# Two-layer transformer over a batch, software-pipelined across sequences

A Trainium2 kernel in raw Bass, and a series of changes to it. Each change is traced through the code, then its result is given.

Each body `i` works on several sequences at once: attention `a0` on sequences `i + 1` and `i`, the expert FFN `f0` on `i` and `i - 1`, attention `a1` on `i - 2` and `i - 3`, and the final FFN `f1` on `i - 3` and `i - 4`. TensorE computes projections, scores and products into PSUM; ScalarE takes exponentials, logarithms, Silu and copies. VectorE does splits, maxima, normalisation, residuals and quantisation, GpSimd does masking and layer-norm scaling, and the sync queue moves rows and stores results. The PSUM slots `SC[0]`, `SC[1]`, `OT`, `MA` and `MB` are reused by several stages in every body. In the bodies, ordering between engines comes from explicit semaphore waits whose targets `count` derives from the sequence number.

## The inputs

The reference program's inputs, by name, type and shape:

~~~text
L0_attn_x: float32 [32, 256, 128]
L0_attn_W_qkv: float32 [16, 128, 24]
L0_attn_b_qkv: float32 [16, 24]
L0_attn_W_proj: float32 [128, 128]
L0_attn_b_proj: float32 [128]
L0_ffn_Wg: float32 [8, 128, 128]
L0_ffn_Wu: float32 [8, 128, 128]
L0_ffn_Wd: float32 [8, 128, 128]
L0_ffn_Wr: float32 [128, 8]
L0_ffn_temperature: float32 [1]
L1_attn_Wq: float32 [128, 128]
L1_attn_Wk: float32 [128, 128]
L1_attn_Wv: float32 [128, 128]
L1_attn_Wo: float32 [128, 128]
L1_attn_alibi_slopes: float32 [16]
L1_attn_power: float32 [1]
L1_ffn_w_gate: float32 [352, 128]
L1_ffn_w_up: float32 [352, 128]
L1_ffn_w_down: float32 [128, 352]
~~~

## The kernel

This version passes the check below. Parts that the changes do not touch are left out, as marked.

~~~python
import itertools
from contextlib import ExitStack
import numpy as np
import concourse.bass as bass
from concourse import mybir
FP32 = mybir.dt.float32
BF16 = mybir.dt.bfloat16
INT32 = mybir.dt.int32
ALU = mybir.AluOpType
ACT = mybir.ActivationFunctionType
AX = mybir.AxisListType
P = 128
T = 256
D = 128
TT = T // P
H, DH = 16, 8
PAIRS = H // 2
BLK = P + T
E, HID = 8, 128
FH = 352
FP = 88
FC = [128, 128, 96]
QB = 16
LN_EPS = 1e-5
PROB_EPS = 1e-6
NEG = -1e30
TERMS = [(0, 0), (0, 1), (1, 0), (1, 1), (0, 2), (2, 0)]
QK_ROWS = len(TERMS) * DH
K_ROWS = 96
VW = 32
CENTER = float(1.0 / np.e)
LOWER = float(0.5 - np.log(4.0 / 3.0))
UPPER = 0.5
ROUND = 1.5 * 2.0 ** 22
A1_SCALE = 16.0 / DH ** 0.5
G_MASKED = float((np.float32(-10000.0) / np.float32(10001.0) + np.float32(1.0)) * np.float32(0.5))
LEAD, LAG = 2, 4
RING0, RING1, RRING = 4, 4, 2
GH = P // VW
GROUPS = H // GH
HEADS_AT = ((0, 0), (1, 1), (1, 1), (1, 1), (1, 1), (1, 1), (1, 2), (2, 1))
QUANT_FIRST = 4
GATE_UP_AT = ((3, 0), (3, 1), (4, 0), (4, 1))
ROUTE_AT = ((5, 0), (5, 1), (7, 1))
HIDDEN_AT = ((6, 0), (6, 1), (7, 0))
class Steps:
    def __init__(self, eng, sem, per_seq, n):
        self.eng, self.sem, self.per_seq, self.n, self.k = eng, sem, per_seq, n, 0
    def mark(self, ins):
        ins.then_inc(self.sem, 1)
        self.k += 1
    def wait(self):
        self.eng.wait_ge(self.sem, self.n * self.per_seq + self.k)
    def close(self):
        assert self.k == self.per_seq, (self.sem, self.k, self.per_seq)
def build(nc, B, x, wq0, wk0, wv0, bq0, bk0, bv0, wo0, bo0, wg, wu, wd, wr, temp,
          wq1, wk1, wv1, wo1, slopes, power, fg, fu, fd, out):
    ctx = ExitStack()
    with ctx:
        def sb(name, shape, dt=FP32):
            return ctx.enter_context(nc.sbuf_tensor(name, shape, dt))
        def ps(name, shape, dt=FP32):
            return ctx.enter_context(nc.psum_tensor(name, shape, dt))
        def sem(name):
            return ctx.enter_context(nc.semaphore(name))
        WQ = {"a0": sb("wq0_sb", [P, D]), "a1": sb("wq1_sb", [P, D])}
        WK = {"a0": sb("wk0_sb", [P, D]), "a1": sb("wk1_sb", [P, D])}
        WV = {"a0": sb("wv0_sb", [P, D]), "a1": sb("wv1_sb", [P, D])}
        WO = {"a0": sb("wo0_sb", [P, D]), "a1": sb("wo1_sb", [P, D])}
# ... lines 70 to 93 left out
        PAIR_COLS = 2 * BLK
# ... lines 95 to 98 left out
        X = [sb("x_in", [P, TT, D]), sb("x_a0", [P, TT, D]), sb("x_f0", [P, TT, D]), sb("x_a1", [P, TT, D])]
# ... lines 100 to 126 left out
        PT = {"a0": pair[0:RING0], "a1": pair[RING0:RING0 + RING1]}
# ... lines 128 to 154 left out
        SC = [ps("sc0", [P, 2, 512]), ps("sc1", [P, 2, 512])]
        OT = ps("ot", [P, 2, 512])
        MA = ps("mm_a", [P, 512])
        MB = ps("mm_b", [P, 512])
        MM = {"a0": MA, "a1": MB}
# ... lines 160 to 221 left out
        def active(n):
            return not isinstance(n, int) or 0 <= n < B
        def count(n, per=1, k=None):
            k = per if k is None else k
            return max(0, min(n * per + k, B * per)) if isinstance(n, int) else n * per + k
        def run_bodies(eng, body):
            first, last = min(LAG + 1, B - LEAD), B - LEAD
            for i in range(-LEAD, first):
                body(i)
            if first < last:
                with eng.Fori(first, last) as i:
                    body(i)
            for i in range(max(first, last), B + LAG):
                body(i)
        def settle(eng):
            eng.sem_inc(settled, 1)
# ... lines 238 to 242 left out
        N_LOADS = len(loads) + 2
        @block.sync
        def _(sp):
            def load_x(n):
                sp.wait_ge(xh_ready[0], count(n - 1))
                settle(sp)
                sp.wait_ge(xb_ready, count(n - 1))
                settle(sp)
                sp.dma_start(X[0][:], x[n].rearrange("(t p) d -> p t d", p=P)).then_inc(x_loaded, 16)
            load_x(0)
            for dst, src in loads:
                sp.dma_start(dst[:], src).then_inc(w_loaded, 16)
            for i, src in enumerate((fg, fu)):
                sp.dma_start(fgu[:, i, :, :], src.rearrange("(c p) k -> p c k", p=FP)).then_inc(w_loaded, 16)
            sp.wait_ge(const_ready, 1)
            sp.dma_start(KS["a0"][QK_ROWS:QK_ROWS + 3], ones3[:]).then_inc(setup_rows, 16)
# ... lines 259 to 268 left out
            def stack(a, n):
                sp.wait_ge(at[a, "parts_ready"], count(n))
                settle(sp)
                sp.wait_ge(at[a, "scored"], count(n - 1, PAIRS))
                settle(sp)
                for t, (i, j) in enumerate(TERMS):
                    r = t * DH
                    sp.dma_start(QS[a][r:r + DH], qkp[a][:, i, 0:T]).then_inc(at[a, "rows_landed"], 16)
                    sp.dma_start(KS[a][r:r + DH], qkp[a][:, j, T:2 * T]).then_inc(at[a, "rows_landed"], 16)
                if a == "a0":
                    sp.dma_start(QS[a][QK_ROWS:QK_ROWS + 3], QS["a1"][K_ROWS - 3:K_ROWS]).then_inc(at[a, "rows_landed"], 16)
            def stack_max(n):
                sp.wait_ge(s_mT, count(n))
                settle(sp)
                sp.dma_start(QS["a0"][QK_ROWS:QK_ROWS + 3], mT[:]).then_inc(s_m_landed, 16)
            def store(n):
                sp.wait_ge(f1_y, count(n))
                settle(sp)
                sp.dma_start(out[n].rearrange("(t p) d -> p t d", p=P), y[:]).then_inc(stored, 16)
# ... lines 288 to 302 left out
        def _(pe):
# ... lines 304 to 317 left out
            def turn_x(i, n, bank):
                pe.wait_ge(xh_ready[i], count(n))
                for t in range(TT):
                    last = turn(bank[:, t * P:(t + 1) * P], xh[i][:, t, :], ident[:])
                last.then_inc(xh_turned[i], 1)
            def make_qk(a, n):
                i = 0 if a == "a0" else 2
                bank = MM[a]
                pe.wait_ge(xT_ready[i], count(n))
                mm(bank[:, 0:P], WQ[a][:], xT[i][:, P:T], start=True, stop=True)
                mm(bank[:, P:T], WQ[a][:], xT[i][:, 0:P], start=True, stop=True)
                mm(bank[:, T:2 * T], WK[a][:], xT[i][:], start=True, stop=True).then_inc(at[a, "qk_made"], 1)
            def make_v(a, n):
                i = 0 if a == "a0" else 2
                pe.wait_ge(at[a, "qk_copied"], count(n, 4))
                if a == "a0":
                    pe.wait_ge(x_ready[1], count(n - 1))
                for t in range(TT):
                    last = mm(MB[:, t * D:(t + 1) * D], xT[i][:, t * P:(t + 1) * P], WV[a][:], start=True, stop=True)
                last.then_inc(at[a, "v_made"], 1)
            def max_scores(n, h):
                q, k, o = QS["a0"], KS["a0"], MA
                if h == 0:
                    pe.wait_ge(at["a0", "rows_landed"], 16 * count(n, 13))
                    pe.wait_ge(at["a0", "qk_copied"], count(n, 4))
                else:
                    pe.wait_ge(s_max_read, count(n, H, h))
                diag = o[:, 0:2 * T].rearrange("p (b k) -> p b k", k=T)[:, :, 0:P]
                mm(diag, identb[:], causal[:, None, :].to_broadcast([P, 2, P]), start=True, stop=False,
                   skip_group_check=True)
                mm(o[:, 0:P], q[:, h, P:T], k[:, h, 0:P], start=False, stop=False, skip_group_check=True)
                last = mm(o[:, P:BLK], q[:, h, 0:P], k[:, h, :], start=False, stop=True, skip_group_check=True)
                last.then_inc(s_max_scored, 1)
            def turn_max(n):
                pe.wait_ge(s_mparts, count(n))
                settle(pe)
                bank = MA[0:3 * H, 0:P].bitcast(BF16)
                for t in range(TT):
                    last = turn(bank[:, t * P:(t + 1) * P], mparts[:, t].rearrange("p c h -> p (c h)"), identb[:])
                last.then_inc(s_m_turned, 1)
            def scores(a, n, p, slot):
                q, k = QS[a], KS[a]
                for j in range(2):
                    h, o = 2 * p + j, SC[slot][:, j]
                    mm(o[:, 0:T], k[:, h, 0:P], q[:, h, :], start=True, stop=True)
                    last = mm(o[:, T:BLK], k[:, h, P:T], q[:, h, 0:P], start=True, stop=True)
                last.then_inc(at[a, "scored"], 1)
            def scores0(n, p):
                if p == 0:
                    pe.wait_ge(s_m_landed, 16 * count(n))
                    pe.wait_ge(s_silu, count(n - 1, 2, 1))
                else:
                    pe.wait_ge(at["a0", "p_exp"], count(n, PAIRS, p))
                scores("a0", n, p, 1)
            def scores1(n, p):
                if p == 0:
                    pe.wait_ge(at["a1", "rows_landed"], 16 * count(n, 12))
                    pe.wait_ge(at["a0", "p_exp"], count(n + 2, PAIRS))
                elif p == 1:
                    pe.wait_ge(x_ready[2], count(n + 1, 2))
                else:
                    pe.wait_ge(s_g, count(n, PAIRS, p - 1))
                scores("a1", n, p, (p + 1) % 2)
            def values(a, n, g):
                if g == 0:
                    pe.wait_ge(at[a, "v_ready"], count(n))
                    pe.wait_ge(at[("a1", "on_ready") if a == "a0" else ("a0", "on_ready")], count(n - 3 if a == "a0" else n + 2))
                pe.wait_ge(at[a, "p_ready"], count(n, PAIRS, 2 * g + 2))
                for t in range(TT):
                    for j in range(GH):
                        h = GH * g + j
                        pt, c = PT[a][(h // 2) % len(PT[a])], VW * j
                        o = OT[c:c + VW, g // 2, (g % 2) * T:(g % 2 + 1) * T]
                        cols, src = (T, pt[:, h % 2, 0:T]) if t == 0 else (P, pt[:, h % 2, T:BLK])
                        last = mm(o[:, 0:cols], V[a][:, t, h, :], src, start=t == 0, stop=t == 1,
                                  tile_position=(0, c))
                last.then_inc(at[a, "p_used"], 1)
            def turn_out(a, n):
                pe.wait_ge(at[a, "ot_copied"], count(n))
                for t in range(TT):
                    for g in range(4):
                        last = turn(OT[:, t, g * P:(g + 1) * P], ots[a][:, g * T + (1 - t) * P:g * T + (2 - t) * P], ident[:])
                last.then_inc(at[a, "ot_turned"], 1)
            def turn_normalised(a, n):
                pe.wait_ge(at[a, "on_ready"], count(n))
                if a == "a0":
                    pe.wait_ge(at["a1", "v_ready"], count(n - 2))
                    pe.wait_ge(x_ready[3], count(n - 3))
                else:
                    pe.wait_ge(at["a1", "v_ready"], count(n + 1))
                for t in range(TT):
                    last = turn(MB[:, t * P:(t + 1) * P], on[a][:, t, :], ident[:])
                last.then_inc(at[a, "on_turned"], 1)
            def project(a, n):
                pe.wait_ge(at[a, "onT_ready"], count(n))
                for t in range(TT):
                    last = mm(MB[:, t * D:(t + 1) * D], onT[a][:, t * P:(t + 1) * P], WO[a][:], start=True, stop=True)
                last.then_inc(at[a, "projected"], 1)
            def route(n):
                pe.wait_ge(xT_ready[1], count(n))
                for t in range(TT):
                    last = mm(MB[:, t * E:(t + 1) * E], xT[1][:, t * P:(t + 1) * P], Wr[:], start=True, stop=True)
                last.then_inc(s_routed, 1)
            def gates(n, half):
                pe.wait_ge(s_g, count(n - 2, PAIRS, PAIRS - 1 + half))
                for e in range(4 * half, 4 * half + 4):
                    o = SC[1 - half][:, (e // 2) % 2, (e % 2) * T:(e % 2 + 1) * T]
                    last = mm(o, Wg[:, e, :], xT[1][:], start=True, stop=True)
                last.then_inc(s_gate, 1)
            def ups(n, u):
                if u < 2:
                    pe.wait_ge(s_silu, count(n, 2))
                else:
                    pe.wait_ge(s_h, count(n, 4, u - 1))
                for e in (2 * u, 2 * u + 1):
                    last = mm(SC[0][:, u % 2, (e % 2) * T:(e % 2 + 1) * T], Wu[:, e, :], xT[1][:], start=True, stop=True)
                last.then_inc(s_up, 1)
            def downs(n, u):
                t, half = u // 2, u % 2
                if u < 2:
                    pe.wait_ge(s_h, count(n, 4, 3 + u))
                else:
                    pe.wait_ge(s_comb, count(n, 4, u - 1))
                for e in range(4 * half, 4 * half + 4):
                    last = mm(SC[0][:, half, (e % 4) * D:(e % 4 + 1) * D], hg[:, e, t * P:(t + 1) * P], Wd[:, e, :],
                              start=True, stop=True)
                last.then_inc(s_down, 1)
            def f1_gate_up(n, k):
                t, g = k // 2, k % 2
                if k == 0:
                    pe.wait_ge(xT_ready[3], count(n))
                else:
                    pe.wait_ge(f1_copied, count(n, 4, k))
                mm(MB[:, 0:FH], xT[3][:, t * P:(t + 1) * P], WguT[:, g, :], start=True, stop=True).then_inc(f1_up, 1)
            def f1_turn(n, t):
                if t == 0:
                    pe.wait_ge(f1_hq, count(n))
                    pe.wait_ge(f1_copied, count(n + 1, 4))
                    pe.wait_ge(s_eneg, count(n + 4))
                else:
                    pe.wait_ge(f1_hT, count(n, 2, 1))
                for c, w in enumerate(FC):
                    last = turn(MB[0:w, c * P:(c + 1) * P], hq[:, t, c * P:c * P + w], ident[:])
                last.then_inc(f1_hturned, 1)
            def f1_project(n):
                pe.wait_ge(f1_hT, count(n, 2))
                for t in range(TT):
                    for c, w in enumerate(FC):
                        last = mm(MB[:, t * D:(t + 1) * D], hqT[0:w, t, c, :], WdT[0:w, c, :], start=(c == 0),
                                  stop=(c == 2))
                last.then_inc(f1_down, 1)
            def between(i, p, j):
                nx, a0, t1, f1 = i + 1, i, i - 3, i - 4
                if active(a0):
                    if (p, j) == (0, 0):
                        turn_normalised("a0", a0)
                    if (p, j) == (0, 1):
                        project("a0", a0)
                    if (p, j) == ROUTE_AT[0]:
                        pe.wait_ge(at["a0", "v_ready"], count(nx))
                        pe.wait_ge(f1_copied, count(t1, 4))
                        turn_x(1, a0, MB)
                    if (p, j) == ROUTE_AT[1]:
                        route(a0)
                if active(nx) and (p, j) == (1, 1):
                    make_v("a0", nx)
                if active(t1):
                    if (p, j) == (2, 1):
                        pe.wait_ge(at["a0", "v_ready"], count(nx))
                        pe.wait_ge(x_ready[1], count(a0))
                        pe.wait_ge(x_ready[3], count(t1))
                        turn_x(3, t1, MB)
                    if (p, j) in GATE_UP_AT:
                        f1_gate_up(t1, GATE_UP_AT.index((p, j)))
                if active(f1):
                    if (p, j) in HIDDEN_AT[:2]:
                        f1_turn(f1, HIDDEN_AT.index((p, j)))
                    if (p, j) == HIDDEN_AT[2]:
                        f1_project(f1)
            def body(i):
# ... lines 498 to 505 left out
                for p in range(PAIRS + 2):
                    if active(a0) and p < PAIRS:
                        scores0(a0, p)
                    if active(f0) and p < 8:
                        ups(f0, p) if p < 4 else downs(f0, p - 4)
                    if p == 0:
                        if active(a1):
                            make_qk("a1", a1)
                    if p == 1:
                        if active(t1):
                            values("a1", t1, GROUPS - 1)
                        if active(nx):
                            make_qk("a0", nx)
                        if active(a1):
                            make_v("a1", a1)
                    if active(t1):
                        if p == 2:
                            turn_out("a1", t1)
                        if p == 3:
                            turn_normalised("a1", t1)
                        if p == 5:
                            project("a1", t1)
                    if active(a0) and p >= 3 and p % 2 == 1:
                        values("a0", a0, (p - 3) // 2)
                if active(a1):
                    scores1(a1, 0)
                if active(a0):
                    turn_out("a0", a0)
                if active(a1):
                    scores1(a1, 1)
                heads = iter(range(H))
                between(i, 0, 0)
                for p in range(PAIRS):
                    for j in range(2):
                        if active(nx):
                            for h in itertools.islice(heads, HEADS_AT[p][j]):
                                max_scores(nx, h)
                        between(i, *((p, 1) if j == 0 else (p + 1, 0)))
                    if active(a1) and p + 2 < PAIRS:
                        scores1(a1, p + 2)
                    if active(a1) and p >= 3 and p % 2 == 1:
                        values("a1", a1, (p - 3) // 2)
                if active(a0):
                    gates(a0, 0)
# ... lines 550 to 555 left out
        def _(act):
            A = nc.scalar.activation
            nc.scalar.preload_act_table_set("natural_log_exp_and_others")
            act.wait_ge(w_loaded, 16 * N_LOADS)
            def copy_xT(i, n, bank):
                act.wait_ge(xh_turned[i], count(n))
                nc.scalar.copy(xT[i][:], bank[:, 0:T]).then_inc(xT_ready[i], 1)
            def copy_qk(a, n):
                act.wait_ge(at[a, "qk_made"], count(n))
                for j, b in enumerate((bq, bk)):
                    dst, src = qk32[a][:, j * T:(j + 1) * T], MM[a][:, j * T:(j + 1) * T]
                    if a == "a0":
                        ins = A(dst, src, ACT.Identity, bias=b[:])
                    else:
                        ins = A(dst, src, ACT.Identity, scale=A1_SCALE if j == 0 else 1.0)
                    ins.then_inc(at[a, "qk_copied"], 1)
                act.wait_ge(at[a, "rows_landed"], 16 * count(n - 1, 13 if a == "a0" else 12))
                for j, b in enumerate((bq, bk)):
                    dst, src = qkp[a][:, 0, j * T:(j + 1) * T], MM[a][:, j * T:(j + 1) * T]
                    if a == "a0":
                        ins = A(dst, src, ACT.Identity, bias=b[:])
                    else:
                        ins = A(dst, src, ACT.Identity, scale=A1_SCALE if j == 0 else 1.0)
                    ins.then_inc(at[a, "qk_copied"], 1)
            def copy_max(n):
                act.wait_ge(s_m_turned, count(n))
                nc.scalar.copy(mT[:], MA[0:3 * H, 0:P].bitcast(BF16)).then_inc(s_mT, 1)
            def exp_pair(n, p):
                act.wait_ge(at["a0", "scored"], count(n, PAIRS, p + 1))
                act.wait_ge(at["a0", "p_used"], count(n, GROUPS, p // 2 + 1 - RING0 // 2))
                A(PT["a0"][p % RING0][:], SC[1][:, :, 0:BLK], ACT.Exp, scale=DH ** -0.5).then_inc(at["a0", "p_exp"], 1)
            def a1_abs(n, p):
                r = rcp[p % RRING][:]
                act.wait_ge(at["a1", "scored"], count(n, PAIRS, p + 1))
                act.wait_ge(s_g, count(n, PAIRS, p + 1 - RRING))
                A(r, SC[(p + 1) % 2][:, :, 0:BLK], ACT.Abs, bias=mhalf[:, 0:1]).then_inc(s_abs, 1)
            def a1_rcp(n, p):
                r = rcp[p % RRING][:]
                act.wait_ge(s_abs, count(n, PAIRS, p + 1))
                A(r, r, ACT.Ln, bias=1.0).then_inc(s_log, 1)
                act.wait_ge(s_log, count(n, PAIRS, p + 1))
                A(r, r, ACT.Exp, scale=-1.0).then_inc(s_rcp, 1)
            def copy_out(a, n):
                act.wait_ge(at[a, "p_used"], count(n, GROUPS))
                nc.scalar.copy(ots[a][:].rearrange("p (b c) -> p b c", b=2), OT[:]).then_inc(at[a, "ot_copied"], 1)
            def copy_onT(a, n):
                act.wait_ge(at[a, "on_turned"], count(n))
                nc.scalar.copy(onT[a][:], MB[:, 0:T]).then_inc(at[a, "onT_ready"], 1)
            def route_exp(n):
                act.wait_ge(s_routed, count(n))
                A(eneg[:].rearrange("p t e -> p (t e)"), MB[:, 0:TT * E], ACT.Exp, scale=ntinv[:]).then_inc(s_eneg, 1)
            def route_weights(n):
                act.wait_ge(s_dist, count(n))
                A(wexp[:], dist[:], ACT.Exp, scale=-10.0)
                A(fbx[:], dist[:], ACT.Exp, scale=-1.0 / 0.3).then_inc(s_wexp, 1)
            def silu_gates(n, half):
                act.wait_ge(s_gate, count(n, 2, half + 1))
                A(sg[:, 4 * half:4 * half + 4, :].rearrange("p (b e) t -> p b (e t)", b=2), SC[1 - half][:],
                  ACT.Silu).then_inc(s_silu, 1)
            def f1_copy(n, k):
                act.wait_ge(f1_up, count(n, 4, k + 1))
                act.wait_ge(f1_hm, count(n - 1))
                dst = (fgr, fur)[k % 2]
                nc.scalar.copy(dst[:, k // 2, :], MB[:, 0:FH]).then_inc(f1_copied, 1)
            def f1_copy_hT(n, t):
                act.wait_ge(f1_hturned, count(n, 2, t + 1))
                nc.scalar.copy(hqT[:, t, 0:2, :], MB[:, 0:2 * P].rearrange("p (c k) -> p c k", k=P))
                nc.scalar.copy(hqT[0:FC[2], t, 2, :], MB[0:FC[2], 2 * P:3 * P]).then_inc(f1_hT, 1)
            def between(i, p, j):
                a0, t1, f1 = i, i - 3, i - 4
                if active(a0):
                    if (p, j) == (0, 0):
                        copy_onT("a0", a0)
                    if (p, j) == ROUTE_AT[0]:
                        copy_xT(1, a0, MB)
                    if (p, j) == ROUTE_AT[1]:
                        route_exp(a0)
                    if (p, j) == ROUTE_AT[2]:
                        route_weights(a0)
                if active(t1):
                    if (p, j) == (2, 1):
                        copy_xT(3, t1, MB)
                    if (p, j) in GATE_UP_AT:
                        f1_copy(t1, GATE_UP_AT.index((p, j)))
                if active(f1) and (p, j) in HIDDEN_AT[:2]:
                    f1_copy_hT(f1, HIDDEN_AT.index((p, j)))
            def body(i):
                nx, a0, f0, a1, t1, f1 = i + 1, i, i - 1, i - 2, i - 3, i - 4
                if active(a1):
                    copy_xT(2, a1, MB)
                if active(nx):
                    copy_xT(0, nx, MA)
                for p in range(PAIRS):
                    if active(a0):
                        exp_pair(a0, p)
                    if active(a1) and p == 0:
                        copy_qk("a1", a1)
                    if active(t1) and p == 1:
                        copy_out("a1", t1)
                    if active(nx) and p == 1:
                        copy_qk("a0", nx)
                    if active(t1):
                        if p == 4:
                            copy_onT("a1", t1)
                if active(a0):
                    copy_out("a0", a0)
                for p in range(PAIRS):
                    if active(a1):
                        a1_abs(a1, p)
                    if p > 0:
                        between(i, p, 0)
                    if active(a1):
                        a1_rcp(a1, p)
                    if p == 0:
                        between(i, p, 0)
                    between(i, p, 1)
                if active(t1):
                    act.wait_ge(f1_copied, count(t1, 4))
                    A(fgr[:], fgr[:], ACT.Silu).then_inc(f1_silu, 1)
                if active(a0):
                    silu_gates(a0, 0)
# ... lines 677 to 680 left out
                nc.scalar.preload_act_table_set("natural_log_exp_and_others")
            run_bodies(act, body)
        @block.vector
        def _(dve):
            V_ = nc.vector
            def quant(st, src, dst, cols, rows_=P, done=None):
                nb = cols // QB
                blk = lambda z: z.rearrange("p (b k) -> p b k", k=QB)
# ... lines 689 to 720 left out
                else:
                    last.then_inc(done, 1)
            def run(steps):
                for _ in steps:
                    pass
            class Setup:
                def __init__(self):
                    self.k = 0
                def mark(self, ins):
                    self.k += 1
                    ins.then_inc(setup_pool, 1)
                def wait(self):
                    dve.wait_ge(setup_pool, self.k)
# ... lines 734 to 774 left out
            def norm(i, n):
                if i == 0:
                    dve.wait_ge(x_loaded, 16 * count(n))
                else:
                    dve.wait_ge(x_ready[i], count(n, 2 if i == 2 else 1))
                st = Steps(dve, ln_step[i], 2, n)
                for t in range(TT):
                    st.mark(V_.bn_stats(stats[i][:, t, :], X[i][:, t, :]))
                st.wait()
                settle(dve)
                V_.bn_aggr(mv[i][:, 0, :], stats[i][:, 0, :])
                V_.bn_aggr(mv[i][:, 1, :], stats[i][:, 1, :]).then_inc(mv_ready[i], 1)
                st.close()
            def split(a, n):
                dve.wait_ge(at[a, "qk_copied"], count(n, 4))
                st = Steps(dve, at[a, "split_step"], 2, n)
                dve.wait_ge(at[a, "rows_landed"], 16 * count(n - 1, 13 if a == "a0" else 12))
                st.mark(V_.tensor_tensor(qkr[a][:], qk32[a][:], qkp[a][:, 0], ALU.subtract))
                yield
                st.wait()
                st.mark(V_.tensor_copy(qkp[a][:, 1], qkr[a][:]))
                yield
                st.wait()
                V_.tensor_tensor(qkp[a][:, 2], qkr[a][:], qkp[a][:, 1], ALU.subtract).then_inc(at[a, "parts_ready"], 1)
                st.close()
            def copy_v(a, n):
                dve.wait_ge(at[a, "v_made"], count(n))
                dve.wait_ge(at[a, "p_used"], count(n - 1, GROUPS))
                src = MB[:, 0:TT * D].rearrange("p (t h d) -> p t h d", t=TT, d=DH)
                dst = V[a][:, :, :, 0:DH]
                if a == "a0":
# ... lines 806 to 808 left out
                else:
                    for t in range(TT):
                        ins = V_.tensor_copy(dst[:, t], src[:, t])
                ins.then_inc(at[a, "v_ready"], 1)
            def read_max(n, h):
                dve.wait_ge(s_max_scored, count(n, H, h + 1))
                V_.tensor_reduce(mx3[:, h, :], MA[:, 0:BLK].rearrange("p (b k) -> p b k", k=P), AX.X,
                                 ALU.max).then_inc(s_max_read, 1)
# ... lines 817 to 828 left out
                st.wait()
                V_.tensor_tensor(mparts[:, :, 2, :], mxr[:], mparts[:, :, 1, :], ALU.subtract).then_inc(s_mparts, 1)
                st.close()
            def g_pair(n, p):
                dve.wait_ge(s_rcp, count(n, PAIRS, p + 1))
                dve.wait_ge(at["a1", "p_used"], count(n, GROUPS, p // 2 + 1 - RING1 // 2))
                V_.scalar_tensor_tensor(PT["a1"][p % RING1][:], SC[(p + 1) % 2][:, :, 0:BLK], 0.5, rcp[p % RRING][:],
                                        ALU.max, ALU.mult).then_inc(s_g, 1)
            def normalise(a, n):
                dve.wait_ge(at[a, "ot_turned"], count(n))
                st = Steps(dve, at[a, "dve_step"], 2, n)
                o = OT[:].rearrange("p t (h c) -> p t h c", c=32)
                if a == "a0":
                    st.mark(V_.tensor_copy(rden[a][:], o[:, :, :, DH]))
                else:
                    st.mark(V_.tensor_scalar(rden[a][:], o[:, :, :, DH], PROB_EPS, None, ALU.add))
                st.wait()
                st.mark(V_.reciprocal(rden[a][:], rden[a][:]))
                st.wait()
                for t in range(TT):
                    ins = V_.tensor_tensor(on[a][:, t].rearrange("p (h d) -> p h d", d=DH), o[:, t, :, 0:DH],
                                           rden[a][:, t, :, None].to_broadcast([P, H, DH]), ALU.mult)
                ins.then_inc(at[a, "on_ready"], 1)
                st.close()
            def residual(a, n):
                dve.wait_ge(at[a, "projected"], count(n))
                src = MB[:, 0:TT * D].rearrange("p (t d) -> p t d", d=D)
                if a == "a0":
                    dve.wait_ge(xb_ready, count(n))
                    dve.wait_ge(x_ready[2], count(n - 1, 2))
                    V_.tensor_tensor(X[1][:], src, xb[:], ALU.add).then_inc(x_ready[1], 1)
                else:
                    dve.wait_ge(x3_copied, count(n - 1))
                    V_.tensor_tensor(X[3][:], src, x2_kept[:], ALU.add).then_inc(x_ready[3], 1)
            F0 = 16 + 8
            def route_dist(n):
# ... lines 865 to 911 left out
            def hidden(n, u):
                dve.wait_ge(s_up, count(n, 4, u + 1))
                dve.wait_ge(s_silu, count(n, 2, u // 2 + 1))
                view = lambda z: z[:, 2 * u:2 * u + 2, :].rearrange("p e t -> p (e t)")
                V_.tensor_tensor(view(hg), SC[0][:, u % 2], view(sg), ALU.mult).then_inc(s_h, 1)
            acc_step = sem("f0_acc_step")
            acc = sb("f0_acc", [P, TT, D])
            def combine(n, u, between):
                t, half = u // 2, u % 2
                dve.wait_ge(s_down, count(n, 4, u + 1))
                if u == 0:
                    dve.wait_ge(f0_step, count(n, F0))
                for e in range(4 * half, 4 * half + 4):
                    if e > 0:
                        dve.wait_ge(acc_step, count(n, TT * (E - 1), t * (E - 1) + e))
                    if e == E - 1:
                        dve.wait_ge(x2_copied, count(n - 1))
                    ins = V_.scalar_tensor_tensor(X[2][:, t, :] if e == E - 1 else acc[:, t, :], SC[0][:, half, (e % 4) * D:(e % 4 + 1) * D],
                                                  wts[:, t, e:e + 1], X[1][:, t, :] if e == 0 else acc[:, t, :], ALU.mult,
                                                  ALU.add)
                    if e < E - 1:
                        ins.then_inc(acc_step, 1)
                    else:
                        ins.then_inc(x_ready[2], 1)
                    next(between, None)
                if half == 0:
                    dve.wait_ge(acc_step, count(n, TT * (E - 1), t * (E - 1) + 4))
                else:
                    dve.wait_ge(x_ready[2], count(n, 2, t + 1))
                dve.sem_inc(s_comb, 1)
            FX, FQ = 9, 9
            def f1_quant_x(n):
                dve.wait_ge(xn3_ready, count(n))
                st = Steps(dve, fx_step, FX, n)
                w = xh[3][:].rearrange("p t d -> p (t d)")
                yield from quant(st, w, w, TT * D, done=xh_ready[3])
                st.close()
            def f1_quant_h(n):
                dve.wait_ge(f1_hm, count(n))
                st = Steps(dve, fq_step, FQ, n)
                w = hq[:].rearrange("p t f -> p (t f)")
                yield from quant(st, w, w, TT * FH, done=f1_hq)
                st.close()
            def f1_residual(n):
                dve.wait_ge(f1_down, count(n))
                dve.wait_ge(stored, 16 * count(n - 1))
                dve.wait_ge(x3_copied, count(n))
                src = MB[:, 0:TT * D].rearrange("p (t d) -> p t d", d=D)
                V_.tensor_tensor(y[:], src, x3_kept[:], ALU.add).then_inc(f1_y, 1)
            def body(i):
                nx, a0, f0, a1, t1, f1 = i + 1, i, i - 1, i - 2, i - 3, i - 4
# ... lines 963 to 971 left out
                for _ in range(4):
                    next(split1, None)
                    next(quant_h, None)
                run(split1)
                if active(f0):
                    hidden(f0, 1)
                if active(a1):
                    copy_v("a1", a1)
                if active(t1):
                    normalise("a1", t1)
                for u in (2, 3):
                    if active(f0):
                        hidden(f0, u)
                    next(split0, None)
                run(split0)
                if active(f0):
                    combine(f0, 0, none)
                if active(t1):
                    residual("a1", t1)
                    norm(3, t1)
                if active(f0):
                    combine(f0, 1, quant_h)
                run(quant_h)
                if active(f0):
                    for u in (2, 3):
                        combine(f0, u, quant_x)
                run(quant_x)
                if active(a0):
                    normalise("a0", a0)
                heads = iter(range(H))
                for p in range(PAIRS):
                    if active(f0) and p == 0:
                        norm(2, f0)
                    if active(a0):
                        if p == 1:
                            residual("a0", a0)
                            norm(1, a0)
                        if p == ROUTE_AT[2][0]:
                            st = route_dist(a0)
                    if active(nx) and p == 2:
                        copy_v("a0", nx)
                    if active(i + 2) and p == 5:
                        norm(0, i + 2)
                    heads_here = list(itertools.islice(heads, sum(HEADS_AT[p]))) if active(nx) else []
                    for h in heads_here[:HEADS_AT[p][0]]:
                        read_max(nx, h)
                    if active(a1):
                        g_pair(a1, p)
                    for h in heads_here[HEADS_AT[p][0]:]:
                        read_max(nx, h)
                    if p == HIDDEN_AT[2][0] and active(f1):
                        f1_residual(f1)
                if active(nx):
                    max_parts(nx)
                if active(a0):
# ... lines 1027 to 1029 left out
        def _(pool):
            G = nc.gpsimd
            step = sem("setup_gpsimd")
            for k, ins in enumerate([
# ... lines 1034 to 1036 left out
                G.memset(KS["a1"][:], 0.0)]):
                ins.then_inc(step, 1)
            pool.wait_ge(step, 10)
            G.affine_select(out=ident[:], in_=ident[:], compare_op=ALU.not_equal, fill=1.0, base=0,
# ... lines 1041 to 1049 left out
            def apply_norm(i, n):
# ... lines 1051 to 1053 left out
                pool.wait_ge(pool_step[i], count(n))
                G.tensor_tensor(rstd[i][:], veps[i][:], mhalf[:], ALU.pow).then_inc(rstd_ready[i], 1)
                pool.wait_ge(rstd_ready[i], count(n))
                pool.wait_ge(xh_turned[i], count(n - 1))
                settle(pool)
                for t in range(TT):
                    ins = G.tensor_scalar(xh[i][:, t, :], X[i][:, t, :], mv[i][:, t, 0:1], rstd[i][:, t:t + 1],
                                          ALU.subtract, ALU.mult)
                ins.then_inc(xn3_ready if i == 3 else xh_ready[i], 1)
            def add_bias(n):
                pool.wait_ge(x_loaded, 16 * count(n))
                pool.wait_ge(x_ready[1], count(n - 1))
                G.tensor_tensor(xb[:], X[0][:], bo[:, None, :].to_broadcast([P, TT, D]), ALU.add).then_inc(xb_ready, 1)
            def mask(z, fill):
                settle(pool)
                z = z[:, :, P:BLK]
                return G.affine_select(out=z, in_=z, compare_op=ALU.is_ge, fill=fill, base=0,
                                       pattern=[[0, 2], [0, 2], [1, P]], channel_multiplier=-1)
            zero, g_masked = pool.to_reg(0.0), pool.to_reg(G_MASKED)
            def mask_exp(n, p):
                pool.wait_ge(at["a0", "p_exp"], count(n, PAIRS, p + 1))
                mask(PT["a0"][p % RING0][:], zero).then_inc(at["a0", "p_ready"], 1)
            def prob_pair(n, p, square):
                pool.wait_ge(s_g, count(n, PAIRS, p + 1))
                z = PT["a1"][p % RING1]
                mask(z[:], g_masked).then_inc(s_gm, 1)
                pool.wait_ge(s_gm, count(n, PAIRS, p + 1))
                if square:
                    ins = G.tensor_tensor(z[:], z[:], z[:], ALU.mult)
                else:
                    ins = G.tensor_tensor(z[:], z[:], pw[:, :, None].to_broadcast([P, 2, BLK]), ALU.pow)
                ins.then_inc(at["a1", "p_ready"], 1)
            def keep_x2(n):
                pool.wait_ge(x_ready[2], count(n, 2))
                pool.wait_ge(x_ready[3], count(n - 1))
                settle(pool)
                G.tensor_copy(x2_kept[:], X[2][:]).then_inc(x2_copied, 1)
            def keep_x3(n):
                pool.wait_ge(x_ready[3], count(n))
                pool.wait_ge(f1_y, count(n - 1))
                settle(pool)
                G.tensor_copy(x3_kept[:], X[3][:]).then_inc(x3_copied, 1)
            def f1_product(n):
                pool.wait_ge(f1_silu, count(n))
                pool.wait_ge(f1_hturned, count(n - 1, 2))
                G.tensor_tensor(hq[:], fgr[:], fur[:], ALU.mult).then_inc(f1_hm, 1)
# ... lines 1100 to 1128 left out
def kernel(L0_attn_x, L0_attn_W_qkv, L0_attn_b_qkv, L0_attn_W_proj, L0_attn_b_proj, L0_ffn_Wg, L0_ffn_Wu,
# ... lines 1130 to 1135 left out
    W = np.asarray(L0_attn_W_qkv)
# ... lines 1137 to 1155 left out
    aps = {k: nc.dram_tensor(f"in_{k}", v.shape, mybir.dt.from_np(v.dtype), kind="ExternalInput").ap()
           for k, v in arrays.items()}
    out = nc.dram_tensor("out", x.shape, FP32, kind="ExternalOutput").ap()
# ... lines 1159 to 1162 left out
~~~

## The check

Each version is built for the chip and then run in the instruction-level simulator with its race detector on. The run must end, and the outputs must be finite and agree with the reference within bounds. A version can fail by a data race (a PSUM bank conflict among them), a semaphore race, a deadlock, NaN or inf, wrong values, a read of memory that it has not written, or a refusal by the build. The simulator fills memory that was never written with NaN and refuses most reads of bytes that still belong to an earlier tile.

## Change 1, to the kernel above

~~~diff
--- before.py
+++ after.py
@@ -365,19 +365,19 @@
             def scores0(n, p):
                 if p == 0:
                     pe.wait_ge(s_m_landed, 16 * count(n))
-                    pe.wait_ge(s_silu, count(n - 1, 2, 1))
+                    pe.wait_ge(s_silu, count(n - 1, 2))
                 else:
                     pe.wait_ge(at["a0", "p_exp"], count(n, PAIRS, p))
                 scores("a0", n, p, 1)
             def scores1(n, p):
                 if p == 0:
                     pe.wait_ge(at["a1", "rows_landed"], 16 * count(n, 12))
+                    pe.wait_ge(x_ready[2], count(n + 1, 2))
+                elif p == 1:
                     pe.wait_ge(at["a0", "p_exp"], count(n + 2, PAIRS))
-                elif p == 1:
-                    pe.wait_ge(x_ready[2], count(n + 1, 2))
                 else:
                     pe.wait_ge(s_g, count(n, PAIRS, p - 1))
-                scores("a1", n, p, (p + 1) % 2)
+                scores("a1", n, p, p % 2)
             def values(a, n, g):
                 if g == 0:
                     pe.wait_ge(at[a, "v_ready"], count(n))
@@ -421,12 +421,12 @@
             def gates(n, half):
                 pe.wait_ge(s_g, count(n - 2, PAIRS, PAIRS - 1 + half))
                 for e in range(4 * half, 4 * half + 4):
-                    o = SC[1 - half][:, (e // 2) % 2, (e % 2) * T:(e % 2 + 1) * T]
+                    o = SC[half][:, (e // 2) % 2, (e % 2) * T:(e % 2 + 1) * T]
                     last = mm(o, Wg[:, e, :], xT[1][:], start=True, stop=True)
                 last.then_inc(s_gate, 1)
             def ups(n, u):
                 if u < 2:
-                    pe.wait_ge(s_silu, count(n, 2))
+                    pe.wait_ge(s_silu, count(n, 2, 1))
                 else:
                     pe.wait_ge(s_h, count(n, 4, u - 1))
                 for e in (2 * u, 2 * u + 1):
@@ -512,10 +512,10 @@
                         if active(a1):
                             make_qk("a1", a1)
                     if p == 1:
+                        if active(nx):
+                            make_qk("a0", nx)
                         if active(t1):
                             values("a1", t1, GROUPS - 1)
-                        if active(nx):
-                            make_qk("a0", nx)
                         if active(a1):
                             make_v("a1", a1)
                     if active(t1):
@@ -588,7 +588,7 @@
                 r = rcp[p % RRING][:]
                 act.wait_ge(at["a1", "scored"], count(n, PAIRS, p + 1))
                 act.wait_ge(s_g, count(n, PAIRS, p + 1 - RRING))
-                A(r, SC[(p + 1) % 2][:, :, 0:BLK], ACT.Abs, bias=mhalf[:, 0:1]).then_inc(s_abs, 1)
+                A(r, SC[p % 2][:, :, 0:BLK], ACT.Abs, bias=mhalf[:, 0:1]).then_inc(s_abs, 1)
             def a1_rcp(n, p):
                 r = rcp[p % RRING][:]
                 act.wait_ge(s_abs, count(n, PAIRS, p + 1))
@@ -610,7 +610,7 @@
                 A(fbx[:], dist[:], ACT.Exp, scale=-1.0 / 0.3).then_inc(s_wexp, 1)
             def silu_gates(n, half):
                 act.wait_ge(s_gate, count(n, 2, half + 1))
-                A(sg[:, 4 * half:4 * half + 4, :].rearrange("p (b e) t -> p b (e t)", b=2), SC[1 - half][:],
+                A(sg[:, 4 * half:4 * half + 4, :].rearrange("p (b e) t -> p b (e t)", b=2), SC[half][:],
                   ACT.Silu).then_inc(s_silu, 1)
             def f1_copy(n, k):
                 act.wait_ge(f1_up, count(n, 4, k + 1))
@@ -650,11 +650,11 @@
                         exp_pair(a0, p)
                     if active(a1) and p == 0:
                         copy_qk("a1", a1)
-                    if active(t1) and p == 1:
-                        copy_out("a1", t1)
                     if active(nx) and p == 1:
                         copy_qk("a0", nx)
                     if active(t1):
+                        if p == 1:
+                            copy_out("a1", t1)
                         if p == 4:
                             copy_onT("a1", t1)
                 if active(a0):
@@ -832,7 +832,7 @@
             def g_pair(n, p):
                 dve.wait_ge(s_rcp, count(n, PAIRS, p + 1))
                 dve.wait_ge(at["a1", "p_used"], count(n, GROUPS, p // 2 + 1 - RING1 // 2))
-                V_.scalar_tensor_tensor(PT["a1"][p % RING1][:], SC[(p + 1) % 2][:, :, 0:BLK], 0.5, rcp[p % RRING][:],
+                V_.scalar_tensor_tensor(PT["a1"][p % RING1][:], SC[p % 2][:, :, 0:BLK], 0.5, rcp[p % RRING][:],
                                         ALU.max, ALU.mult).then_inc(s_g, 1)
             def normalise(a, n):
                 dve.wait_ge(at[a, "ot_turned"], count(n))
@@ -983,18 +983,15 @@
                     if active(f0):
                         hidden(f0, u)
                     next(split0, None)
+                    next(quant_h, None)
                 run(split0)
-                if active(f0):
-                    combine(f0, 0, none)
+                run(quant_h)
                 if active(t1):
                     residual("a1", t1)
                     norm(3, t1)
                 if active(f0):
-                    combine(f0, 1, quant_h)
-                run(quant_h)
-                if active(f0):
-                    for u in (2, 3):
-                        combine(f0, u, quant_x)
+                    for u in range(4):
+                        combine(f0, u, quant_x if u > 1 else none)
                 run(quant_x)
                 if active(a0):
                     normalise("a0", a0)
@@ -1017,6 +1014,8 @@
                         read_max(nx, h)
                     if active(a1):
                         g_pair(a1, p)
+                    if p == 1:
+                        run(quant_h)
                     for h in heads_here[HEADS_AT[p][0]:]:
                         read_max(nx, h)
                     if p == HIDDEN_AT[2][0] and active(f1):
~~~

The change swaps the `SC` slots of `scores1`, its readers and the gates, adjusts their waits, issues `make_qk("a0", nx)` earlier, drains `quant_h` earlier and moves `combine(f0, 0)` after `residual("a1", t1)`. Two things are to be checked: whether each write to `SC[0]` and `SC[1]` waits for that slot's last reader, and whether `residual` and `downs` can both proceed with `combine(f0, 0)` placed later.

`scores1(n, 0)` writes `SC[0]` once `x_ready[2]` reaches `count(n + 1, 2)`; `combine` increments it once per `t`, so both halves have been read. `scores1(n, 1)` writes `SC[1]` after all eight `exp_pair` reads. From `p = 2` the `s_g` wait covers pair `p - 2`, and `a1_abs` and `g_pair` index `p % 2` as well. `gates` writes `SC[0]` after seven `g_pair` calls, pair 6 being the last there, and `SC[1]` after eight. `ups` waits for the Silu that reads `SC[0]`, `scores0` for the one that reads `SC[1]`. Every write follows its slot's readers.

On VectorE, `residual("a1", t1)` needs `project`, issued by TensorE at `p == 5`. Ahead of it stand `downs(f0, 0)` and `downs(f0, 1)`, which wait for three and four `s_h` increments from `hidden`, not for `s_comb`. `downs(f0, 2)`, at `p == 6`, is the first to need `combine(f0, 0)`, and that has its `s_down` from `p == 4`. The waits form no circle, and `quant_h` is exhausted before `quant_x` starts.

Verdict: it passes the check.

Result: the version passed the check.

## Change 2, on top of change 1

~~~diff
--- before.py
+++ after.py
@@ -329,7 +329,7 @@
                 mm(bank[:, T:2 * T], WK[a][:], xT[i][:], start=True, stop=True).then_inc(at[a, "qk_made"], 1)
             def make_v(a, n):
                 i = 0 if a == "a0" else 2
-                pe.wait_ge(at[a, "qk_copied"], count(n, 4))
+                pe.wait_ge(at[a, "qk_copied"], count(n, 2))
                 if a == "a0":
                     pe.wait_ge(x_ready[1], count(n - 1))
                 for t in range(TT):
@@ -339,7 +339,7 @@
                 q, k, o = QS["a0"], KS["a0"], MA
                 if h == 0:
                     pe.wait_ge(at["a0", "rows_landed"], 16 * count(n, 13))
-                    pe.wait_ge(at["a0", "qk_copied"], count(n, 4))
+                    pe.wait_ge(at["a0", "qk_copied"], count(n, 2))
                 else:
                     pe.wait_ge(s_max_read, count(n, H, h))
                 diag = o[:, 0:2 * T].rearrange("p (b k) -> p b k", k=T)[:, :, 0:P]
@@ -536,11 +536,11 @@
                 heads = iter(range(H))
                 between(i, 0, 0)
                 for p in range(PAIRS):
-                    for j in range(2):
-                        if active(nx):
-                            for h in itertools.islice(heads, HEADS_AT[p][j]):
-                                max_scores(nx, h)
-                        between(i, *((p, 1) if j == 0 else (p + 1, 0)))
+                    between(i, p, 1)
+                    if active(nx):
+                        for h in itertools.islice(heads, sum(HEADS_AT[p])):
+                            max_scores(nx, h)
+                    between(i, p + 1, 0)
                     if active(a1) and p + 2 < PAIRS:
                         scores1(a1, p + 2)
                     if active(a1) and p >= 3 and p % 2 == 1:
@@ -564,14 +564,6 @@
                 act.wait_ge(at[a, "qk_made"], count(n))
                 for j, b in enumerate((bq, bk)):
                     dst, src = qk32[a][:, j * T:(j + 1) * T], MM[a][:, j * T:(j + 1) * T]
-                    if a == "a0":
-                        ins = A(dst, src, ACT.Identity, bias=b[:])
-                    else:
-                        ins = A(dst, src, ACT.Identity, scale=A1_SCALE if j == 0 else 1.0)
-                    ins.then_inc(at[a, "qk_copied"], 1)
-                act.wait_ge(at[a, "rows_landed"], 16 * count(n - 1, 13 if a == "a0" else 12))
-                for j, b in enumerate((bq, bk)):
-                    dst, src = qkp[a][:, 0, j * T:(j + 1) * T], MM[a][:, j * T:(j + 1) * T]
                     if a == "a0":
                         ins = A(dst, src, ACT.Identity, bias=b[:])
                     else:
@@ -662,12 +654,9 @@
                 for p in range(PAIRS):
                     if active(a1):
                         a1_abs(a1, p)
-                    if p > 0:
-                        between(i, p, 0)
+                    between(i, p, 0)
                     if active(a1):
                         a1_rcp(a1, p)
-                    if p == 0:
-                        between(i, p, 0)
                     between(i, p, 1)
                 if active(t1):
                     act.wait_ge(f1_copied, count(t1, 4))
@@ -786,9 +775,12 @@
                 V_.bn_aggr(mv[i][:, 1, :], stats[i][:, 1, :]).then_inc(mv_ready[i], 1)
                 st.close()
             def split(a, n):
-                dve.wait_ge(at[a, "qk_copied"], count(n, 4))
-                st = Steps(dve, at[a, "split_step"], 2, n)
+                dve.wait_ge(at[a, "qk_copied"], count(n, 2))
+                st = Steps(dve, at[a, "split_step"], 3, n)
                 dve.wait_ge(at[a, "rows_landed"], 16 * count(n - 1, 13 if a == "a0" else 12))
+                st.mark(V_.tensor_copy(qkp[a][:, 0], qk32[a][:]))
+                yield
+                st.wait()
                 st.mark(V_.tensor_tensor(qkr[a][:], qk32[a][:], qkp[a][:, 0], ALU.subtract))
                 yield
                 st.wait()
@@ -991,7 +983,7 @@
                     norm(3, t1)
                 if active(f0):
                     for u in range(4):
-                        combine(f0, u, quant_x if u > 1 else none)
+                        combine(f0, u, quant_x if u > 0 else none)
                 run(quant_x)
                 if active(a0):
                     normalise("a0", a0)
@@ -1014,8 +1006,6 @@
                         read_max(nx, h)
                     if active(a1):
                         g_pair(a1, p)
-                    if p == 1:
-                        run(quant_h)
                     for h in heads_here[HEADS_AT[p][0]:]:
                         read_max(nx, h)
                     if p == HIDDEN_AT[2][0] and active(f1):
~~~

The change moves the `qkp[a][:, 0]` write from `copy_qk` to `split`, lowers `qk_copied` to two per sequence, reorders `max_scores` and `copy_onT`, and starts `quant_x` earlier. Two things are to be checked: whether `qk_copied`, `split_step` and `rows_landed` order every access to `qk32` and `qkp`, and whether the new order of `between` and `max_scores` leaves no circular wait with `read_max` and `g_pair`.

`copy_qk` now holds two Activations, each incrementing `qk_copied`, and `make_v`, `max_scores` and `split` wait for `count(n, 2)`, so both reads of `MM[a]` and both writes of `qk32` are over. `split` then waits for the 13 or 12 row copies of sequence `n - 1` before it writes `qkp`. The Trainium skill's VectorE page says a same-engine read after write is not safe by itself; three marks and three `st.wait()` calls separate the four operations, and `close` expects three. TensorE makes the next `qk_made` only after waiting for `rows_landed`, so `qk32` is free by then.

Neither `between` waits directly on `s_max_scored` or `s_max_read`, and what TensorE's `between` needs from VectorE, directly or through ScalarE, stands ahead of the `read_max` calls of the same `p`, so placing it before the heads blocks nothing. At `p = 6` the third `max_scores` needs a `read_max` behind `g_pair(a1, 6)`; that needs `scores1(a1, 6)`, issued at `p = 4`, and `f1_turn(f1, 0)`, issued at the end of `p = 5`. `copy_onT` at `p = 0` needs `turn_normalised`, issued before the loop. No circle closes.

Verdict: it passes the check.

Result: the version passed the check.

## Change 3, to the kernel above

~~~diff
--- before.py
+++ after.py
@@ -512,10 +512,10 @@
                         if active(a1):
                             make_qk("a1", a1)
                     if p == 1:
+                        if active(nx):
+                            make_qk("a0", nx)
                         if active(t1):
                             values("a1", t1, GROUPS - 1)
-                        if active(nx):
-                            make_qk("a0", nx)
                         if active(a1):
                             make_v("a1", a1)
                     if active(t1):
@@ -983,18 +983,15 @@
                     if active(f0):
                         hidden(f0, u)
                     next(split0, None)
+                    next(quant_h, None)
                 run(split0)
-                if active(f0):
-                    combine(f0, 0, none)
+                run(quant_h)
                 if active(t1):
                     residual("a1", t1)
                     norm(3, t1)
                 if active(f0):
-                    combine(f0, 1, quant_h)
-                run(quant_h)
-                if active(f0):
-                    for u in (2, 3):
-                        combine(f0, u, quant_x)
+                    for u in range(4):
+                        combine(f0, u, quant_x if u > 1 else none)
                 run(quant_x)
                 if active(a0):
                     normalise("a0", a0)
~~~

The change issues `make_qk("a0", nx)` before the last `values("a1", t1, ...)`, finishes `quant_h` before `residual("a1", t1)`, and moves `combine(f0, 0)` after that residual. Two things are to be checked: whether `make_qk` can go first while `copy_out("a1", t1)` still precedes `copy_qk("a0", nx)`, and whether `project`, `downs` and `combine` form no circular wait through `s_comb`.

`make_qk("a0", nx)` writes `MA` and waits only for `xT_ready[0]`, which ScalarE gives in `copy_xT(0, nx, MA)` before its first `exp_pair`. At `p == 1` ScalarE issues `copy_out("a1", t1)`, then `copy_qk("a0", nx)`. `copy_out` waits for four `p_used` increments, the fourth from `values("a1", t1, GROUPS - 1)`, directly behind `make_qk` on TensorE. That call writes `OT`, not `MA`, and waits for `p_ready` of `t1`, which does not depend on that `copy_qk`. The result in `MA` stays until it is copied, so both queues advance.

`residual("a1", t1)` waits for `project`, which TensorE issues at `p == 5`. The two `downs` calls ahead of it, at `p == 4` and `p == 5`, wait for three and four `s_h` increments; all come from `hidden`, which never waits for `s_comb`. `downs(f0, 2)` at `p == 6` is the first to need `s_comb`, one increment, and `combine(f0, 0)` supplies it after the residual, using the `s_down` from `p == 4`. `downs(f0, 3)` needs `combine(f0, 1)`, whose `s_down` came at `p == 5`. No circle exists.

Verdict: it passes the check.

Result: the version passed the check.
